# A change to a kernel

A Trainium2 kernel in raw Bass. Each change is traced through the code before it is run; then its result is given, and at the end why.

## The inputs

From the reference program:

~~~python
kernel_name = 'mk_gnn_preln_d4_gnn_r8_d888a6'
~~~

The reference program's inputs, by name, type and shape:

~~~text
x: float32 [6250, 256]
src: int32 [106250]
dst: int32 [106250]
edge_attr_64: float32 [106250, 64]
edge_weight: float32 [106250]
L0_gnn_fw1: float32 [256, 64]
L0_gnn_fb1: float32 [256]
L0_gnn_fw2: float32 [256, 256]
L0_gnn_fb2: float32 [256]
L0_gnn_w1: float32 [256, 256]
L0_gnn_w2: float32 [256, 256]
L0_gnn_b2: float32 [256]
L0_gnn_w3: float32 [256, 256]
L0_gnn_b3: float32 [256]
L1_gnn_W0: float32 [256, 256]
L1_gnn_att_src0: float32 [1, 8, 32]
L1_gnn_att_dst0: float32 [1, 8, 32]
L1_gnn_b0: float32 [256]
L1_gnn_W1: float32 [64, 256]
L1_gnn_att_src1: float32 [1, 1, 64]
L1_gnn_att_dst1: float32 [1, 1, 64]
L1_gnn_b1: float32 [64]
L2_gnn_W: float32 [256, 256]
L2_gnn_b: float32 [256]
L3_gnn_W1: float32 [256, 64]
L3_gnn_b1: float32 [64]
L3_gnn_g1: float32 [64]
L3_gnn_be1: float32 [64]
L3_gnn_W2: float32 [64, 2]
L3_gnn_b2: float32 [2]
L3_gnn_g2: float32 [2]
L3_gnn_be2: float32 [2]
L3_gnn_Wd: float32 [2, 256]
L3_gnn_bd: float32 [256]
~~~

## The kernel

This version passes the check below. Parts that the changes do not touch are left out, as marked.

~~~python
from contextlib import ExitStack, contextmanager
import concourse.bass as bass
from concourse import mybir
F32 = mybir.dt.float32
I32 = mybir.dt.int32
U32 = mybir.dt.uint32
U8 = mybir.dt.uint8
ALU = mybir.AluOpType
ACT = mybir.ActivationFunctionType
AX = mybir.AxisListType
P = 128
N = 6250
# ... lines 13 to 15 left out
PLANES = KH + 1
TILES = 832
GT = 4
GROUPS = TILES // GT
NB = 4
ITERS = GROUPS // NB
CT = 4
CN = CT * P
# ... lines 24 to 41 left out
SEG = GT * NB
BANKS = ((0, 512), (512, 1024))
INPUTS = {
    "x": ([NP, D], F32), "src_cols": ([P, TILES], I32), "dst_cols": ([P, TILES], I32),
    "src_runs": ([P, TILES], I32), "dst_flat": ([1, TILES * P + 2], I32),
    "prev_cols": ([P, TILES], I32), "next_cols": ([P, TILES], I32), "ew_cols": ([P, TILES], F32),
# ... lines 48 to 72 left out
class Phase:
# ... lines 74 to 82 left out
    def sb(self, name, shape, dtype=F32):
        return self.stack.enter_context(self.nc.sbuf_tensor(f"{self.tag}_{name}", shape, dtype))
    def ps(self, name, cols, rows=P):
        return self.stack.enter_context(self.nc.psum_tensor(f"{self.tag}_{name}", [rows, cols], F32))
# ... lines 87 to 99 left out
def on_all(ap, n, rows=P):
    return ap.rearrange("(a n) -> a n", a=1).broadcast_to([rows, n])
def node_rows(ap, c):
    return ap[bass.ds(c * CN, CN), :].rearrange("(t p) n -> p t n", p=P)
class Chunk:
    def __init__(self, base, pairs=None):
        self.p = base % 2
        self.n = base if pairs is None else pairs * 2 + base
        self.k = base // 2 if pairs is None else pairs + base // 2
def staggered(eng, step, lag, count=CHUNKS, peel=PEEL):
    def outside(s):
        step(lambda j: Chunk(s - j) if 0 <= s - j < count else None)
    for s in range(peel):
        outside(s)
    with eng.Fori(0, (count - peel) // 2) as pairs:
        for q in range(2):
            step(lambda j: Chunk(peel + q - j, pairs))
    for s in range(count, count + lag):
        outside(s)
class Norm:
    def __init__(self, ph, shared):
        self.ph, self.nc, self.shared = ph, ph.nc, shared
        pair = lambda name, shape: [ph.sb(f"{name}{p}", shape) for p in range(2)]
        self.X = pair("X", [P, CT, D])
        self.norm = pair("norm", [P, CT, D])
        self.hT = pair("hT", [P, KH, CN])
        self.stats = pair("stats", [P, CT, 6])
        self.mv = pair("mv", [P, CT, 2])
        self.std = pair("std", [P, CT])
        self.rstd = pair("rstd", [P, CT])
# ... lines 130 to 183 left out
def wait_stored(eng, ph, stored, c, each=16):
# ... lines 185 to 191 left out
        last = nc.scalar.activation(flat[:, lo:hi], psO[c.p][:, lo:hi], ACT.Copy)
    last.then_inc(o_done, 1)
def store_out(nc, pool, ph, O, table, c, o_done, stored):
    hold(pool, ph, o_done, c.n + 3)
    pool.dma_start(node_rows(table, c.n), O[c.p][:, :, :]).then_inc(stored[c.p], 16)
# ... lines 197 to 205 left out
def constants(nc, dram, sh):
    with Phase(nc, "const") as ph:
        iota_i = ph.sb("iota_i", [P, P], I32)
        base_b = ph.sb("base_b", [P, TILES], I32)
        part_i, pair_i = ph.sb("part_i", [P, 1], I32), ph.sb("pair_i", [P, 1], I32)
# ... lines 211 to 213 left out
        with nc.Block() as block:
# ... lines 215 to 231 left out
            def _(dve):
                nc.vector.memset(sh["ones"][:, :], 1.0)
# ... lines 234 to 239 left out
                nc.vector.tensor_copy(sh["pair"][:, :], pair_i[:, :])
                dve.wait_ge(loaded, 48)
                nc.vector.tensor_tensor(sh["rel"][:, :], sh["dst_sb"][:, :], base_b[:, :],
                                        ALU.subtract).then_inc(rel_done, 1)
                dve.wait_ge(rel_done, 2)
def embed0(nc, dram, sh):
    with Phase(nc, "n0") as ph:
        nm = Norm(ph, sh)
        w = ph.sb("w", [P, KH, D])
        O = pair_of(ph, "O", [P, CT, D])
        psO = psum_pair(ph, "psO")
        w_in = ph.sem("w_in")
        x_in = [ph.sem(f"x_in{p}") for p in range(2)]
        stored = [ph.sem(f"stored{p}") for p in range(2)]
        mm_done = ph.sem("mm_done", 2)
        o_done = ph.sem("o_done", 2)
        ph.begin()
        with nc.Block() as block:
            @block.sync
            def _(sp):
                sp.dma_start(w[:, :, :], by_half(dram["w1_t"])).then_inc(w_in, 16)
                def step(at):
                    c = at(0)
                    hold(sp, ph, nm.norm_done, c.n + 1)
                    sp.dma_start(nm.X[c.p][:, :, :], node_rows(dram["x"], c.n)).then_inc(x_in[c.p], 16)
                staggered(sp, step, 0)
            @block.gpsimd
            def _(pool):
                staggered(pool, lambda at: store_out(nc, pool, ph, O, dram["tab0"], at(0), o_done, stored), 0)
                all_stored(pool, stored)
            @block.vector
            def _(dve):
                def step(at):
                    if at(0):
                        dve.wait_ge(x_in[at(0).p], at(0).k * 16 + 16)
                        nm.statistics(dve, at(0))
                    if at(1):
                        nm.normalize(dve, at(1))
                staggered(dve, step, 1)
            @block.scalar
            def _(act):
                act.preload_act_table_set(EXP_LN)
                def step(at):
                    if at(0):
                        nm.deviations(act, at(0))
                    if at(2):
                        copy_out(nc, act, ph, O, psO, at(2), mm_done, stored, o_done)
                    if at(1):
                        nm.relu(act, at(1), mm_done)
                staggered(act, step, 2)
            @block.tensor
            def _(pe):
                pe.wait_ge(w_in, 16)
                def step(at):
                    if at(0):
                        nm.transpose(pe, at(0))
                    if at(1):
                        c = at(1)
                        pe.wait_ge(nm.hT_done, c.n + 3)
                        pe.wait_ge(o_done, c.n + 1)
                        project(nc, psO[c.p], nm.hT[c.p], w).then_inc(mm_done, 1)
                staggered(pe, step, 1)
def gather_all(nc, pool, ph, sh, table, rows, idx, used, per, idx_done, gathered):
    def indices(it, q):
        nc.gpsimd.tensor_copy(idx[q][:, :], sh["src_sb"][:, bass.ds(it * SEG, SEG)]).then_inc(idx_done, 1)
# ... lines 305 to 325 stand in the diff
        if coef is None:
            last = nc.vector.tensor_scalar(sel[:, t, :], sh["iota"][:, :], col, None, ALU.is_equal)
        else:
            last = nc.vector.tensor_scalar(sel[:, t, :], sh["iota"][:, :], col,
                                           coef[:, bass.ds(g * GT + t, 1)], ALU.is_equal, ALU.mult)
    return last
def window_bases(eng, regs, sh, g):
    eng.load(regs, sh["dst_sb"][0:1, bass.ds(g * GT, GT)])
    return [eng.snap(r, min_val=0, max_val=PAD_DST) for r in regs]
class WindowBases:
    def __init__(self, eng, sh, tag, lag):
        self.eng, self.sh, self.lag, self.body = eng, sh, lag, None
        self.regs = [eng.alloc_register(f"{tag}_base{t}") for t in range(NB * GT)]
    def step(self, it, b, first):
        if first:
            return None if b < self.lag else self.group(b - self.lag)
        if b == 0:
            self.body = self.load(it * (NB * GT) - self.lag * GT, NB * GT)
        return self.body[b * GT:(b + 1) * GT]
    def group(self, g):
        return self.load(g * GT, GT)
    def load(self, tile, n):
        self.eng.load(self.regs[:n], self.sh["dst_sb"][0:1, bass.ds(tile, n)])
        return [self.eng.snap(r, min_val=0, max_val=PAD_DST) for r in self.regs[:n]]
def back(it, b, n):
    return (it, b - n) if b >= n else (it - 1, b - n + NB)
def skewed(eng, step, tail):
    for b in range(NB):
        step(0, b, True)
    with eng.Fori(1, ITERS) as it:
        for b in range(NB):
            step(it, b, False)
    tail(ITERS - 1)
def edges_schnet(nc, dram, sh, acc):
    with Phase(nc, "l0") as ph:
        edge = [ph.sb(f"edge{i}", [P, GT * P]) for i in range(2)]
        fw1 = ph.sb("fw1", [P, D])
        fw2 = ph.sb("fw2", [P, KH, D])
        fb1 = ph.sb("fb1", [P, KH])
        fb2 = ph.sb("fb2", [P, D])
        cut = ph.sb("cut", [P, TILES])
        cut_i = ph.sb("cut_i", [P, TILES], I32)
        cut_f = ph.sb("cut_f", [P, TILES])
        half_pi = ph.sb("half_pi", [P, 1])
        rows = [ph.sb(f"rows{i}", [P, GT, D]) for i in range(NB)]
        idx = [ph.sb(f"idx{i}", [P, SEG], I32) for i in range(2)]
        sel = [ph.sb(f"sel{i}", [P, GT, P]) for i in range(NB)]
        mag = [ph.sb(f"mag{i}", [P, KH, GT * P]) for i in range(2)]
        pos = [ph.sb(f"pos{i}", [P, KH, GT * P]) for i in range(2)]
        ssp = [ph.sb(f"ssp{i}", [P, KH, GT * P]) for i in range(2)]
        msg = [ph.sb(f"msg{i}", [P, GT, D]) for i in range(2)]
        psz = ph.ps("psz", 2 * KH * 512)
        psw = ph.ps("psw", 1024)
        psa = ph.ps("psa", 1024)
        S = ph.sem
        w_in, cut_sem, setup, bias_mm = S("w_in"), S("cut"), S("setup"), S("bias_mm")
        edge_in = [S("edge_in0"), S("edge_in1")]
        gathered = [S(f"gathered{i}") for i in range(NB)]
        idx_done = S("idx_done")
        z_done = S("z_done", 3)
        z_free = S("z_free", 2)
        mag_done, exp_done, ln_done = S("mag_done"), S("exp_done"), S("ln_done")
        ssp_done = S("ssp_done", 2)
        w_done = S("w_done", 4)
        biased = S("biased")
        msg_done = S("msg_done", 2 * NB)
        sel_done = S("sel_done")
        win_done = S("win_done", 2 * NB)
        added = S("added", GT)
        ph.begin()
        with nc.Block() as block:
            @block.sync
            def _(sp):
# ... lines 399 to 404 left out
                with sp.Fori(0, ITERS) as it:
# ... lines 406 to 410 left out
            def _(pool):
                gather_all(nc, pool, ph, sh, dram["tab0"], rows, idx, msg_done, 2, idx_done, gathered)
            @block.scalar
            def _(act):
# ... lines 415 to 418 left out
                with act.Fori(0, ITERS) as it:
# ... lines 420 to 438 left out
            def _(dve):
# ... lines 440 to 457 left out
                def select(it, b, t):
                    g = it * NB + b
                    if t == 0:
                        dve.wait_ge(win_done, 2 * g + 2)
                    ins = nc.vector.tensor_scalar(sel[b][:, t, :], sh["iota"][:, :], sh["rel"][:, bass.ds(g * GT + t, 1)],
                                                  cut[:, bass.ds(g * GT + t, 1)], ALU.is_equal, ALU.mult)
                    if t == GT - 1:
                        ins.then_inc(sel_done, 1)
                def bias(it, b, h):
                    g = it * NB + b
                    dve.wait_ge(w_done, 2 * g + h + 5)
                    if h == 0:
                        dve.wait_ge(win_done, 2 * g + 6)
# ... lines 471 to 473 left out
                def message(it, b, h):
                    g = it * NB + b
                    if h == 0:
                        dve.wait_ge(gathered[b], it * 64 + 64)
                    m = msg[b % 2][:, 2 * h:2 * h + 2, :]
                    dve.wait_ge(biased, 2 * g + h + 3)
                    nc.vector.tensor_tensor(m, m, rows[b][:, 2 * h:2 * h + 2, :], ALU.mult).then_inc(msg_done, 1)
                def add(it, b, bases, t):
                    g = it * NB + b
                    if t % 2 == 0:
                        dve.wait_ge(win_done, 2 * g + t // 2 + 2 * NB + 1)
                    dve.wait_ge(added, GT * g + t + GT)
                    a = acc[:, :, bass.ds(bases[t], P)]
                    nc.vector.tensor_tensor(a, a, psa[:, t * D:(t + 1) * D].rearrange("p (k r) -> p k r", k=KH),
                                            ALU.add).then_inc(added, 1)
# ... lines 489 to 531 left out
            def _(pe):
                pe.wait_ge(w_in, 96)
                for k in range(KH):
                    last = nc.tensor.matmul(psw[:, 0:D], sh["ones"][:, :], fw2[:, k, :], start=(k == 0), stop=(k == KH - 1))
# ... lines 536 to 558 left out
                def windows(it, b):
                    g = it * NB + b
                    pe.wait_ge(sel_done, g + 1)
                    for h in range(2):
                        pe.wait_ge(msg_done, 2 * g + h + 2 * NB + 1)
                        pe.wait_ge(added, GT * g + 2 * h + 2)
                        for t in (2 * h, 2 * h + 1):
                            for k in range(KH):
                                last = nc.tensor.matmul(psa[:, t * D + k * P:t * D + (k + 1) * P],
                                                        msg[b % 2][:, t, k * P:(k + 1) * P], sel[b][:, t, :],
                                                        start=True, stop=True)
                        last.then_inc(win_done, 1)
                def step(it, b, first):
# ... lines 572 to 575 left out
                    if not first or b >= 3:
                        windows(*back(it, b, 3))
                def tail(it):
                    filters(it, NB - 2)
                    windows(it, NB - 3)
                    filters(it, NB - 1)
                    windows(it, NB - 2)
                    windows(it, NB - 1)
                skewed(pe, step, tail)
def nodes_schnet(nc, dram, sh, acc):
    with Phase(nc, "n1") as ph:
# ... lines 587 to 597 left out
        S = ph.sem
# ... lines 599 to 612 left out
        with nc.Block() as block:
            @block.sync
            def _(sp):
# ... lines 616 to 622 left out
                for h in range(HEADS):
                    p = (h * HID) % P
                    for j, name in enumerate(("att_src", "att_dst")):
# ... lines 626 to 719 left out
            def _(pe):
                pe.wait_ge(w_in, 16 * 22)
                for k in range(KH):
                    last = nc.tensor.matmul(psO[0][:, 0:D], sh["ones"][:, :], w3[:, k, :], start=(k == 0), stop=(k == KH - 1))
# ... lines 724 to 765 left out
def edges_max(nc, dram, sh, a_src, seg_max):
    SH = SEG * HEADS
    with Phase(nc, "mx") as ph:
        prev_c, next_c = ph.sb("prev_c", [P, TILES], I32), ph.sb("next_c", [P, TILES], I32)
        last_b = ph.sb("last_b", [P, TILES], I32)
        pen = [ph.sb(f"pen{i}", [P, TILES]) for i in range(2)]
        out_seg = [ph.sb(f"out_seg{i}", [P, TILES]) for i in range(2)]
        slot = [ph.sb(f"slot{i}", [P, SEG, HEADS]) for i in range(2)]
        idx = [ph.sb(f"idx{i}", [P, SEG // 2], I32) for i in range(2)]
        pen_x = ph.sb("pen_x", [P, 2, SEG, HEADS])
# ... lines 776 to 778 left out
        ends = ph.sb("ends", [P, 2, ITERS])
        row = {n: ph.sb(f"row_{n}", [HEADS, TILES], I32) for n in ("first", "last", "prev", "next")}
# ... lines 781 to 788 left out
        part = ph.sb("part", [P, TILES], I32)
# ... lines 790 to 795 left out
        S = ph.sem
# ... lines 797 to 803 left out
        filled = S("filled")
        gathered = [S("gathered0"), S("gathered1")]
# ... lines 806 to 816 left out
        with nc.Block() as block:
# ... lines 818 to 837 left out
            def _(pool):
                with pool.Fori(0, ITERS // 2) as i2:
                    for q in range(2):
# ... lines 841 to 843 left out
                        nc.gpsimd.tensor_copy(idx[q][:, :], sh["src_sb"][:, bass.ds(it * SEG, SEG // 2)]).then_inc(idx_done, 1)
                        hold(pool, ph, idx_done, it + 1)
                        for t in range(SEG // 2):
                            nc.gpsimd.indirect_dma_start(
                                out=slot[q][:, t, :], out_offset=None, in_=dram["tab_as"][:, :],
                                in_offset=bass.IndirectOffsetOnAxis(ap=idx[q][:, t:t + 1].bitcast(U32), axis=0),
                            ).then_inc(gathered[q], 16)
            @block.scalar
            def _(act):
                act.wait_ge(link, 4)
                def penalties(c):
                    act.wait_ge(scan_done, c.n + 1)
                    for w in range(2):
                        last = nc.scalar.activation(
                            pen_x[:, w, :, :], pen[w][:, bass.ds(c.n * SEG, SEG)].unsqueeze(2)
                            .to_broadcast([P, SEG, HEADS]), ACT.Copy)
# ... lines 860 to 869 left out
                def keep_values(c):
                    act.wait_ge(gathered[c.p], (c.k + 1) * (8 * SEG))
                    act.wait_ge(filled, c.n * 2 + 2)
# ... lines 873 to 885 left out
                staggered(act, step, 1, ITERS, 2)
            @block.vector
            def _(dve):
# ... lines 889 to 906 left out
                def one_hots(c):
                    for u in range(2):
                        dve.wait_ge(st_ps, c.n * 2 + u + 1)
                        for t in range(GT):
                            tile = c.n * SEG + (SEG // 2 + u * GT + t)
# ... lines 912 to 914 left out
                def fill(c, u):
                    first = c.n * (2 * GT) + u * GT
                    for t in range(GT):
                        dve.wait_ge(looked, first + (t + 1 + 2 * GT))
                        tile = c.n * SEG + (SEG // 2 + u * GT + t)
# ... lines 920 to 927 left out
                    at_slot = SEG // 2 + u * GT
                    nc.vector.tensor_reduce(slot[c.p][:, at_slot:at_slot + GT, :].rearrange("p t h -> p (t h)"),
                                            own[:, :, :, :].rearrange("p t h i -> p (t h) i"),
                                            mybir.AxisListType.X, ALU.add).then_inc(filled, 1)
                    dve.wait_ge(filled, c.n * 2 + u + 1)
# ... lines 933 to 956 left out
                staggered(dve, step, 2, ITERS, 2)
# ... lines 958 to 963 left out
                for w in range(2):
                    dve.wait_ge(ends_ps, w + 1)
                    for k in range(2):
                        half = slice(k * SEG // 2, (k + 1) * SEG // 2)
                        last = nc.vector.tensor_copy(
                            tile_max[:, w, :].rearrange("h (b t) -> h t b", t=SEG)[:, half, :],
                            ps[0:HEADS, 512 + k * 512:512 + k * 512 + SEG // 2 * ITERS].rearrange("h (t b) -> h t b", b=ITERS))
# ... lines 971 to 980 left out
                dve.wait_ge(kept, ITERS + 1)
# ... lines 982 to 989 left out
            def _(pe):
# ... lines 991 to 1003 left out
                def look_up(c, u, tiles):
                    pe.wait_ge(st_done, c.n * 2 + u + 2)
                    for t in tiles:
# ... lines 1007 to 1009 left out
                def values(c):
                    pe.wait_ge(gathered[c.p], (c.k + 1) * (8 * SEG))
                    pe.wait_ge(filled, c.n * 2 + 2)
# ... lines 1013 to 1034 left out
                staggered(pe, step, 1, ITERS, 2)
                pe.wait_ge(ends_done, 2 * ITERS + 2)
                pe.wait_ge(kept, ITERS + 1)
                pe.wait_ge(pent_done, ITERS)
                for w in range(2):
                    if w == 1:
                        pe.wait_ge(ends_in, 1)
                    for t in range(SEG):
                        col = 512 + t // (SEG // 2) * 512 + t % (SEG // 2) * ITERS
                        last = nc.tensor.matmul(ps[0:HEADS, col:col + ITERS], sh["ident"][:, t * HEADS:(t + 1) * HEADS],
                                                ends[:, w, :], start=True, stop=True)
                    last.then_inc(ends_ps, 1)
def edges_gat(nc, dram, sh, a_src, seg_max, acc):
    W2 = 2 * HEADS
    with Phase(nc, "l1") as ph:
        next_c = ph.sb("next_c", [P, TILES], I32)
        is_last = ph.sb("is_last", [P, TILES])
        rows = [ph.sb(f"rows{i}", [P, GT, D]) for i in range(NB)]
        idx = [ph.sb(f"idx{i}", [P, SEG], I32) for i in range(2)]
        sel = [ph.sb(f"sel{i}", [P, GT, P]) for i in range(NB)]
# ... lines 1055 to 1062 left out
        psa = ph.ps("psa", 2 * PLANES * 512)
        S = ph.sem
        loaded, setup = S("loaded"), S("setup")
        gathered = [S(f"gathered{i}") for i in range(NB)]
        win_in = [S(f"win_in{i}") for i in range(NB)]
        idx_done, sel_done = S("idx_done"), S("sel_done")
# ... lines 1069 to 1075 left out
        win_done = S("win_done", NB)
        added = S("added", 2 * GT)
        ph.begin()
        with nc.Block() as block:
            @block.sync
            def _(sp):
                sp.dma_start(next_c[:, :], dram["next_cols"][:, :]).then_inc(loaded, 16)
                regs = [sp.alloc_register(f"l1_row{t}") for t in range(GT)]
                with sp.Fori(0, ITERS) as it:
                    for b in range(NB):
                        g = it * NB + b
                        hold(sp, ph, exp_in, g + 1)
                        for t, base in enumerate(window_bases(sp, regs, sh, g)):
                            sp.dma_start(win[b][:, t, :], dram["att_tab"][bass.ds(base, P), :]).then_inc(win_in[b], 16)
            @block.gpsimd
            def _(pool):
                gather_all(nc, pool, ph, sh, dram["tab1"], rows, idx, win_done, 1, idx_done, gathered)
            @block.scalar
            def _(act):
# ... lines 1095 to 1100 left out
                def weights(it, b):
                    g = it * NB + b
                    act.wait_ge(logits, g + 3)
                    act.wait_ge(win_done, g + 1)
# ... lines 1105 to 1111 left out
            def _(dve):
# ... lines 1113 to 1119 left out
                def select(it, b, t):
                    g = it * NB + b
                    if t == 0:
                        dve.wait_ge(win_done, g + 1)
                    ins = nc.vector.tensor_scalar(sel[b][:, t, :], sh["iota"][:, :], sh["rel"][:, bass.ds(g * GT + t, 1)],
                                                  None, ALU.is_equal)
                    if t == GT - 1:
                        ins.then_inc(sel_done, 1)
                def logits_of(it, b, step):
# ... lines 1129 to 1145 left out
                    else:
                        dve.wait_ge(link, g * 3 + 4)
                        dve.wait_ge(win_done, g + 1)
# ... lines 1149 to 1152 left out
                def message(it, b, t):
                    if t == 0:
                        dve.wait_ge(gathered[b], it * 64 + 64)
                        dve.wait_ge(w_done, it * NB + b + 1)
                    m = rows[b][:, t, :].rearrange("p (h n) -> p h n", n=HID)
# ... lines 1158 to 1161 left out
                def add(it, b, bases, t):
                    g = it * NB + b
                    if t == 0:
                        dve.wait_ge(win_done, g + NB + 1)
                    dve.wait_ge(added, GT * g + t + 2 * GT)
                    a = acc[:, :, bass.ds(bases[t], P)]
                    half = psa[:, (b % 2) * PLANES * 512:(b % 2 + 1) * PLANES * 512]
                    nc.vector.tensor_tensor(a, a, half.rearrange("p (k c) -> p k c", c=512)[:, :, t * P:(t + 1) * P],
                                            ALU.add).then_inc(added, 1)
# ... lines 1171 to 1195 left out
            def _(pe):
                def transpose(it, b):
                    g = it * NB + b
                    pe.wait_ge(sel_done, g + 1)
                    pe.wait_ge(st_done, g + 1)
                    for t in range(GT):
                        last = nc.tensor.transpose(pst[:, t * P:(t + 1) * P], sel[b][:, t, :], sh["ident"][:, :])
                    last.then_inc(st_ps, 1)
                def expand(it, b):
# ... lines 1205 to 1208 left out
                    for t in range(GT):
                        col = (b % 2) * GT * W2 + t * W2
                        last = nc.tensor.matmul(pse[:, col:col + W2], sel_t[b % 2][:, t, :], win[b][:, t, :],
                                                start=True, stop=True)
                    last.then_inc(exp_in, 1)
                def windows(it, b):
                    g = it * NB + b
                    pe.wait_ge(msg_done, g + 1)
                    pe.wait_ge(added, GT * (g + 1))
                    for t in range(GT):
                        for k in range(PLANES):
                            col = ((b % 2) * PLANES + k) * 512 + t * P
                            left = rows[b][:, t, k * P:(k + 1) * P] if k < KH else wx[b][:, t, :]
                            last = nc.tensor.matmul(psa[:, col:col + P], left, sel[b][:, t, :], start=True, stop=True)
                    last.then_inc(win_done, 1)
                def step(it, b, first):
# ... lines 1225 to 1227 left out
                    if not first or b >= 2:
                        windows(*back(it, b, 2))
                def tail(it):
                    expand(it, 3)
                    windows(it, 2)
                    windows(it, 3)
                skewed(pe, step, tail)
def nodes_gat(nc, dram, sh, acc):
    W2 = 2 * HEADS
    with Phase(nc, "n2") as ph:
# ... lines 1238 to 1246 left out
        S = ph.sem
# ... lines 1248 to 1257 left out
        with nc.Block() as block:
# ... lines 1259 to 1338 left out
                    ch = Chain(dve, link_a, c.n * 3)
                    dd = nm.psT[c.p][:, 0:CT * W2].rearrange("p (t n) -> p t n", n=W2)
                    flat = H[c.p][:, :, :].rearrange("p t n -> p (t n)")
                    heads = H[c.p][:, :, :].rearrange("p t (h n) -> p (t h) n", n=HID)
                    dve.wait_ge(w_done, c.n + 1)
                    ch.link(nc.vector.scalar_tensor_tensor(out=den[c.p][:, :, :], in0=dd[:, :, 0:HEADS], scalar=1e-16,
                                                           in1=self_w[c.p][:, :, :], op0=ALU.add, op1=ALU.add))
                    ch.link(nc.vector.reciprocal(den[c.p][:, :, :], den[c.p][:, :, :]))
                    dve.wait_ge(h_in[c.p], c.k * 16 + 16)
                    ch.link(nc.vector.tensor_tensor(heads, heads, self_w[c.p][:, :, :].rearrange("p t h -> p (t h)")
                                                    .unsqueeze(2).to_broadcast([P, CT * HEADS, HID]), ALU.mult))
                    for lo, hi in BANKS:
                        last = nc.vector.tensor_tensor(flat[:, lo:hi], flat[:, lo:hi], psO[c.p][:, lo:hi], ALU.add)
                    last.then_inc(link_h, 1)
                    dve.wait_ge(link_h, 2 * c.n + 1)
                    nc.vector.tensor_tensor(heads, heads, den[c.p][:, :, :].rearrange("p t h -> p (t h)")
                                            .unsqueeze(2).to_broadcast([P, CT * HEADS, HID]), ALU.mult).then_inc(link_h, 1)
                def residual(c):
                    dve.wait_ge(exp_done, c.n + 1)
                    nc.vector.scalar_tensor_tensor(out=H[c.p][:, :, :], in0=H[c.p][:, :, :], scalar=0.0,
                                                   in1=neg[c.p][:, :, :], op0=ALU.max, op1=ALU.add).then_inc(link_x, 1)
                    dve.wait_ge(link_x, c.n + 1)
                    dve.wait_ge(x_in[c.p], c.k * 16 + 16)
                    nc.vector.scalar_tensor_tensor(out=nm.X[c.p][:, :, :], in0=H[c.p][:, :, :], scalar=-1.0,
                                                   in1=nm.X[c.p][:, :, :], op0=ALU.add, op1=ALU.add).then_inc(x_done, 1)
                    dve.wait_ge(x_done, c.n + 1)
                    nm.statistics(dve, c)
                def step(at):
                    if at(0):
                        own_logit(at(0))
                    if at(1):
                        residual(at(1))
                    if at(0):
                        attention(at(0))
                    if at(1):
                        nm.normalize(dve, at(1))
                staggered(dve, step, 1)
            @block.tensor
            def _(pe):
                pe.wait_ge(w_in, 48)
                def unstage(c):
                    pe.wait_ge(staged, c.n + 1)
                    pe.wait_ge(o_done, c.n + 1)
                    pe.wait_ge(nm.hT_done, c.n + 1)
                    for t in range(CT):
                        for k in range(KH):
                            col = t * D + k * P
                            nc.tensor.transpose(psO[c.p][:, col:col + P], stage[c.p][:, k, t * P:(t + 1) * P],
                                                sh["ident"][:, :])
                    for t in range(CT):
                        last = nc.tensor.transpose(nm.psT[c.p][:, t * W2:(t + 1) * W2],
                                                   stage_d[c.p][:, t * P:(t + 1) * P], sh["ident"][0:W2, 0:W2])
                    last.then_inc(back_done, 1)
                def table(c):
                    pe.wait_ge(nm.hT_done, c.n + 3)
                    project(nc, psO[c.p], nm.hT[c.p], w).then_inc(mm_done, 1)
                def step(at):
                    if at(0):
                        unstage(at(0))
                    if at(1):
                        nm.transpose(pe, at(1))
                        table(at(1))
                staggered(pe, step, 1)
def edges_rows(nc, dram, sh, tag, table, width, acc, count=None, split=False):
    blocks = [(0, P), (P, P)] if width == D else [(0, width)]
# ... lines 1404 to 1411 stand in the diff
            low_b, high_b = ph.sb("low_b", [P, TILES], U8), ph.sb("high_b", [P, TILES], U8)
            runs_in, bytes_done, bytes_out = ph.sem("runs_in"), ph.sem("bytes_done"), ph.sem("bytes_out")
# ... lines 1414 to 1423 stand in the diff
        with nc.Block() as block:
            if split:
                @block.sync
                def _(sp):
                    sp.dma_start(runs[:, :], dram["src_runs"][:, :]).then_inc(runs_in, 16)
                    for i, (name, part) in enumerate((("lo_row", low_b), ("hi_row", high_b))):
                        sp.wait_ge(bytes_done, i + 3)
                        sp.dma_start(dram[name].rearrange("a (p n) -> (a p) n", p=P), part[:, :]).then_inc(bytes_out, 16)
                    sp.wait_ge(bytes_out, 32)
            @block.gpsimd
            def _(pool):
                gather_all(nc, pool, ph, sh, table, rows, idx, win_done, 1, idx_done, gathered)
            @block.vector
            def _(dve):
                regs = [dve.alloc_register(f"{tag}_base{t}") for t in range(GT)]
                if split:
                    dve.wait_ge(runs_in, 16)
                    nc.vector.tensor_scalar(low[:, :], runs[:, :], P - 1, None, ALU.bitwise_and).then_inc(bytes_done, 1)
                    nc.vector.tensor_scalar(high[:, :], runs[:, :], 7, None, ALU.logical_shift_right).then_inc(bytes_done, 1)
                    dve.wait_ge(bytes_done, 2)
                    nc.vector.tensor_copy(low_b[:, :], low[:, :]).then_inc(bytes_done, 1)
                    nc.vector.tensor_copy(high_b[:, :], high[:, :]).then_inc(bytes_done, 1)
                if count is not None:
                    nc.vector.memset(count[:, :], 0.0)
                    nc.vector.memset(acc[:, :, :], 0.0).then_inc(cleared, 1)
# ... lines 1449 to 1460 stand in the diff
                        if width == D:
                            a = acc[:, :, bass.ds(bases[t], P)]
                            p = psa[:, col:col + wide].rearrange("p (k r) -> p k r", k=KH)
                        else:
                            a = acc[:, bass.ds(bases[t], P)]
                            p = psa[0:rows_n, col:col + wide]
                        nc.vector.tensor_tensor(a, a, p, ALU.add).then_inc(added, 1)
                        if count is not None:
                            a = count[:, bass.ds(bases[t], P)]
                            col = ((b % 2) * GT + t) * P
                            nc.vector.tensor_tensor(a, a, psc[:, col:col + P], ALU.add).then_inc(added, 1)
                def step(it, b, first):
                    select(it, b)
                    if not first or b >= 1:
                        add(*back(it, b, 1))
# ... lines 1476 to 1497 stand in the diff
        w = ph.sb("w", [P, KH, H3])
        deg_c = ph.sb("deg_c", [P, NT])
        dinv_b = ph.sb("dinv_b", [P, NT, H3])
        inv, dinv_c = ph.sb("inv", [P, NT]), ph.sb("dinv_c", [P, NT])
        upto, runs, ends = ph.sb("upto", [P, P]), ph.sb("runs", [P, NT]), ph.sb("ends", [P, NT])
        stage = pair_of(ph, "stage", [P, KH, CN])
        O = pair_of(ph, "O", [P, CT, H3])
        psO = psum_pair(ph, "psO")
        S = ph.sem
        w_in, deg_out, deg_in, staged, back_done, cols_done, rooted, cols_in, spread, roots, x_done = (S(s) for s in (
            "w_in", "deg_out", "deg_in", "staged", "back_done", "cols_done", "rooted", "cols_in", "spread", "roots", "x_done"))
        counted = S("counted")
        x_in = [S(f"x_in{p}") for p in range(2)]
        x_stored, o_stored = ([S(f"{n}{p}") for p in range(2)] for n in ("x_stored", "o_stored"))
        mm_done = S("mm_done", 2)
        o_done = S("o_done", 2)
        ph.begin()
        with nc.Block() as block:
            @block.sync
            def _(sp):
                sp.dma_start(w[:, :, :], by_half(dram["gcn_w1"])).then_inc(w_in, 16)
                sp.dma_start(dram["deg_row"][:, :], deg[0:1, 0:NP]).then_inc(deg_out, 16)
                sp.wait_ge(deg_out, 16)
                with nc.allow_non_contiguous_dma(reason="one degree for each partition and node tile"):
                    sp.dma_start(deg_c[:, :], dram["deg_row"].rearrange("a (t p) -> p (a t)", p=P)).then_inc(deg_in, 16)
                def step(at):
                    if at(0):
                        c = at(0)
                        hold(sp, ph, nm.norm_done, c.n + 1)
                        wait_stored(sp, ph, x_stored, c)
                        sp.dma_start(nm.X[c.p][:, :, :], node_rows(dram["x2"], c.n)).then_inc(x_in[c.p], 16)
                    if at(1):
                        c = at(1)
                        hold(sp, ph, x_done, c.n + 1)
                        sp.dma_start(node_rows(dram["x3"], c.n), nm.X[c.p][:, :, :]).then_inc(x_stored[c.p], 16)
                staggered(sp, step, 1)
                all_stored(sp, x_stored)
            @block.gpsimd
            def _(pool):
                staggered(pool, lambda at: store_out(nc, pool, ph, O, dram["tab3"], at(0), o_done, o_stored), 0)
                all_stored(pool, o_stored)
            @block.scalar
            def _(act):
                act.wait_ge(deg_in, 16)
                nc.scalar.activation(dinv_c[:, :], deg_c[:, :], ACT.Sqrt, bias=sh["ones"][:, 0:1]).then_inc(rooted, 1)
                act.wait_ge(rooted, 1)
                act.preload_act_table_set(EXP_LN)
                act.wait_ge(deg_out, 16)
                for c in range(CHUNKS):
                    act.wait_ge(spread, c + 1)
                    nc.scalar.activation(deg[0:H3, c * CN:(c + 1) * CN], psO[c % 2][0:H3, 0:CN], ACT.Copy).then_inc(roots, 1)
                def step(at):
                    if at(0):
                        c = at(0)
                        if not (isinstance(c.n, int) and c.n < 2):
                            act.wait_ge(back_done, c.n - 1)
                        for k in range(KH):
                            last = nc.scalar.activation(stage[c.p][:, k, :], acc[:, k, bass.ds(c.n * CN, CN)], ACT.Copy)
                        last.then_inc(staged, 1)
                    if at(1):
                        nm.relu(act, at(1), mm_done)
                    if at(0):
                        nm.deviations(act, at(0))
                staggered(act, step, 1)
            @block.vector
            def _(dve):
# ... lines 1564 to 1571 left out
                ch.link(nc.vector.tensor_tensor_scan(runs[:, :], sh["ones"][:, 0:NT], psO[0][:, 512 + NT:512 + 2 * NT], -1.0,
# ... lines 1573 to 1590 left out
                def scaled(c):
                    dve.wait_ge(mm_done, c.n + 3)
                    wait_stored(dve, ph, o_stored, c)
                    col = bass.ds(c.n * CN, CN)
                    nc.vector.tensor_tensor(acc3[:, col], psO[c.p][0:H3, 512:512 + CN], deg[0:H3, col], ALU.mult)
# ... lines 1596 to 1606 left out
            def _(pe):
# ... lines 1608 to 1611 left out
                nc.tensor.matmul(psO[0][:, 512 + NT:512 + 2 * NT], sh["ones"][:, :], deg_c[:, :],
# ... lines 1613 to 1622 left out
                def unstage(c):
                    pe.wait_ge(staged, c.n + 1)
                    pe.wait_ge(o_done, c.n + 1)
                    for t in range(CT):
                        for k in range(KH):
                            col = t * D + k * P
                            last = nc.tensor.transpose(psO[c.p][:, col:col + P], stage[c.p][:, k, t * P:(t + 1) * P],
# ... lines 1630 to 1649 left out
def batch_norm(nc, dve, ch, acc, dinv, bias, gamma, beta, stats, mv, shift, std_in, std_out, rows):
    ch.link(nc.vector.tensor_tensor(acc[:, 0:NP], acc[:, 0:NP], dinv[0:rows, 0:NP], ALU.mult))
    ch.link(nc.vector.tensor_scalar(acc[:, 0:NP], acc[:, 0:NP], bias, None, ALU.add))
    for i, lo in enumerate(range(0, N, FMAX)):
        last = nc.vector.bn_stats(stats[:, i, :], acc[:, lo:min(lo + FMAX, N)])
# ... lines 1655 to 1661 left out
def nodes_gcn(nc, dram, sh, dinv, acc3, acc4):
    with Phase(nc, "n4") as ph:
# ... lines 1664 to 1669 left out
        HC = CN // 2
        S = ph.sem
# ... lines 1672 to 1676 left out
        with nc.Block() as block:
            @block.sync
            def _(sp):
                sp.dma_start(w2[:, :], dram["gcn_w2"][:, :]).then_inc(w_in, 16)
                for j, name in enumerate(("gcn_b1", "gcn_g1", "gcn_be1")):
                    sp.dma_start(par[:, j:j + 1], dram[name].rearrange("(p a) -> p a", a=1)).then_inc(w_in, 16)
            @block.scalar
            def _(act):
# ... lines 1685 to 1687 left out
                with act.Fori(0, CHUNKS) as c:
# ... lines 1689 to 1693 left out
            def _(dve):
# ... lines 1695 to 1698 left out
                with dve.Fori(0, CHUNKS) as c:
                    for h in range(2):
                        dve.wait_ge(mm_done, c * 2 + h + 3)
                        col = bass.ds(c * CN + h * HC, HC)
                        nc.vector.tensor_tensor(acc4[:, col], ps[0:OC, h * 512:h * 512 + HC], dinv[0:OC, col],
                                                ALU.mult).then_inc(o_done, 1)
            @block.tensor
            def _(pe):
                pe.wait_ge(w_in, 64)
                with pe.Fori(0, CHUNKS) as c:
# ... lines 1709 to 1713 left out
def edges_pairs(nc, dram, sh, acc4, last_edge, has):
    W = NT * OC
    SP_N = SEG * P
# ... lines 1717 to 1721 left out
    with Phase(nc, "l4") as ph:
# ... lines 1723 to 1730 left out
        dst_l, prev_l = ph.sb("dst_l", [P, BANKS4, RUN], I32), ph.sb("prev_l", [P, BANKS4, RUN], I32)
# ... lines 1732 to 1738 left out
        first_r, prev_r, last_r = (ph.sb(n, [OC, BANKS4 * LANES], I32) for n in ("first_r", "prev_r", "last_r"))
# ... lines 1740 to 1746 left out
        S = ph.sem
# ... lines 1748 to 1758 left out
        with nc.Block() as block:
            @block.sync
            def _(sp):
# ... lines 1762 to 1784 left out
                with sp.Fori(1, ITERS // 2) as pair:
                    for q in range(2):
                        load(pair * 2 + q, q)
# ... lines 1788 to 1796 left out
            def _(pool):
                pool.wait_ge(stored, 16 * BANKS4)
                for t in range(NT):
# ... lines 1800 to 1802 left out
                    nc.gpsimd.indirect_dma_start(
                        out=node[:, t, :], out_offset=None, in_=dram["sums"][:, :],
# ... lines 1805 to 1807 left out
            def _(act):
# ... lines 1809 to 1814 left out
                with act.Fori(0, ITERS // 2) as pair:
                    for q in range(2):
                        it = pair * 2 + q
                        act.wait_ge(bytes_in[q], pair * 32 + 32)
# ... lines 1819 to 1830 left out
            def _(dve):
# ... lines 1832 to 1851 left out
                def one_hot(q, pair):
                    b = NB - 1
                    it = pair * 2 + q
                    dve.wait_ge(bytes_in[q], pair * 32 + 32)
# ... lines 1856 to 1858 left out
                def mask(q, pair, b):
                    g = (pair * 2 + q) * NB + b
                    dve.wait_ge(looked, g + 1 + NB)
                    if b == 0:
                        dve.wait_ge(reduced, pair * 2 + q + 1)
                    nc.vector.scalar_tensor_tensor(out=own[q * NB + b][:, :], in0=hi_b[q][:, b * RUN:(b + 1) * RUN],
                                                   scalar=sh["pair"][:, 0:1], in1=psg[:, b * RUN:(b + 1) * RUN],
                                                   op0=ALU.is_equal, op1=ALU.mult).then_inc(masked, 1)
                with dve.Fori(0, ITERS // 2) as pair:
                    for q in range(2):
                        one_hot(q, pair)
                        for b in range(NB):
                            mask(q, pair, b)
# ... lines 1872 to 1876 left out
                dve.wait_ge(reduced, ITERS + 2)
# ... lines 1878 to 1909 left out
            def _(pe):
# ... lines 1911 to 1924 left out
                def reduce(it):
                    bank, k = it // KQ, it % KQ
                    pe.wait_ge(masked, (it + 1) * NB + 2 * NB)
                    for j in range(NB):
                        last = nc.tensor.matmul(psv[j * Q:(j + 1) * Q, bank * RUN:(bank + 1) * RUN],
                                                pick[:, KQ - 1 - k:KQ - 1 - k + OC * KQ], own[it % 2 * NB + j][:, :],
                                                start=(k == 0), stop=(k == KQ - 1 or it == ITERS - 1))
                    last.then_inc(reduced, 1)
                for it in range(ITERS):
# ... lines 1934 to 1937 left out
                reduce(ITERS - 1)
# ... lines 1939 to 1962 left out
def nodes_out(nc, dram, sh, dinv, acc4):
    with Phase(nc, "n5") as ph:
# ... lines 1965 to 1972 left out
        S = ph.sem
# ... lines 1974 to 1981 left out
        with nc.Block() as block:
            @block.sync
            def _(sp):
                sp.dma_start(wd[:, :], dram["gcn_wd"][:, :]).then_inc(w_in, 16)
                sp.dma_start(bd[:, :], on_all(dram["gcn_bd"], D)).then_inc(w_in, 16)
                for j, name in enumerate(("gcn_b2", "gcn_g2", "gcn_be2")):
# ... lines 1988 to 2042 left out
def bass_gnn_stack(nc, dram):
    with ExitStack() as ctx:
        def keep(name, shape, dtype=F32):
            return ctx.enter_context(nc.sbuf_tensor(name, shape, dtype))
        sh = {"ident": keep("ident", [P, P]), "iota": keep("iota", [P, P]), "ones": keep("ones", [P, P]),
              "eps": keep("eps", [P, 1]), "part": keep("part", [P, 1]), "pair": keep("pair", [P, 1]), "src_sb": keep("src_sb", [P, TILES], I32),
              "dst_sb": keep("dst_sb", [P, TILES], I32), "rel": keep("rel", [P, TILES])}
# ... lines 2050 to 2060 left out
        with nc.sbuf_tensor("deg", [P, NW], F32) as deg, nc.sbuf_tensor("acc3", [H3, NW], F32) as acc3, \
                nc.sbuf_tensor("last_edge", [P, NT], I32) as last_edge, nc.sbuf_tensor("has", [P, NT], F32) as has:
# ... lines 2063 to 2070 left out
def layout(i):
    import numpy as np
    def padded(a, rows, value=0):
        out = np.full((rows, *a.shape[1:]), value, a.dtype)
# ... lines 2075 to 2114 left out
~~~

## The check

Each version is built for the chip and then run in the instruction-level simulator with its race detector on. The run must end, and the outputs must be finite and agree with the reference within bounds. A version can fail by a data race, a semaphore race, a deadlock, NaN or inf, wrong values, a read of memory that it has not written, or a refusal by the build. The simulator fills memory that was never written with NaN and refuses most reads of bytes that still belong to an earlier tile. The race detector takes semaphore waits and drains, with what follows from them, as order. Queue order serves between TensorE's matmuls and transposes, except in the row-tile case below; on another engine it does not order a compute instruction's write after an earlier compute instruction's read, whatever the distance. It also counts as data races, when nothing orders them, two engines on one PSUM bank and 32-partition quadrant, reads included; two matmuls from different row tiles of one tiling mode into one bank and quadrant; and two Pool instructions in which different Q7 cores both read or both write the same 16 partitions, the cores being counted from each operand's start partition. A wait on an engine's compute instruction covers its earlier compute instructions. Most reads of SBUF or PSUM bytes last written under another tensor's name are refused, padding included.

## Change 1, to the kernel above

~~~diff
--- before.py
+++ after.py
@@ -305,21 +305,23 @@
     def tiles(it, q, more):
         hold(pool, ph, idx_done, it + 1)
         for b in range(NB):
+            r = (q * NB + b) % len(rows)
             hold(pool, ph, used, (it * NB + b) * per + per)
             if b == NB - 1 and more:
-                indices(it + 1, 1 - q)
+                indices(it + 1, (q + 1) % len(idx))
             for t in range(GT):
                 j = b * GT + t
                 nc.gpsimd.indirect_dma_start(
-                    out=rows[b][:, t, :], out_offset=None, in_=table[:, :],
+                    out=rows[r][:, t, :], out_offset=None, in_=table[:, :],
                     in_offset=bass.IndirectOffsetOnAxis(ap=idx[q][:, j:j + 1].bitcast(U32), axis=0),
-                ).then_inc(gathered[b], 16)
+                ).then_inc(gathered[r], 16)
+    turns = len(idx)
     indices(0, 0)
-    with pool.Fori(0, ITERS // 2 - 1) as pair:
-        for q in range(2):
-            tiles(pair * 2 + q, q, True)
-    for q in range(2):
-        tiles(ITERS - 2 + q, q, q == 0)
+    with pool.Fori(0, ITERS // turns - 1) as turn:
+        for q in range(turns):
+            tiles(turn * turns + q, q, True)
+    for q in range(turns):
+        tiles(ITERS - turns + q, q, q < turns - 1)
 def select_group(nc, sel, sh, g, coef=None):
     for t in range(GT):
         col = sh["rel"][:, bass.ds(g * GT + t, 1)]
@@ -1404,8 +1406,8 @@
     wide = len(blocks) * P
     rows_n = min(width, P)
     with Phase(nc, tag) as ph:
-        rows = [ph.sb(f"rows{i}", [P, GT, width]) for i in range(NB)]
-        idx = [ph.sb(f"idx{i}", [P, SEG], I32) for i in range(2)]
+        rows = [ph.sb(f"rows{i}", [P, GT, width]) for i in range(2 * NB)]
+        idx = [ph.sb(f"idx{i}", [P, SEG], I32) for i in range(4)]
         sel = [ph.sb(f"sel{i}", [P, GT, P]) for i in range(NB)]
         if split:
             runs, low, high = (ph.sb(n, [P, TILES], I32) for n in ("runs", "low", "high"))
@@ -1414,10 +1416,10 @@
         psa = ph.ps("psa", 2 * GT * wide)
         psc = ph.ps("psc", 2 * GT * P)
         S = ph.sem
-        gathered = [S(f"gathered{i}") for i in range(NB)]
+        gathered = [S(f"gathered{i}") for i in range(2 * NB)]
         idx_done, sel_done = S("idx_done"), S("sel_done")
         cleared = S("cleared")
-        win_done = S("win_done", NB)
+        win_done = S("win_done", 2 * NB)
         adds = 1 if count is None else 2
         added = S("added", 2 * GT * adds)
         ph.begin()
@@ -1449,12 +1451,12 @@
                     dve.wait_ge(cleared, 1)
                 def select(it, b):
                     g = it * NB + b
-                    dve.wait_ge(win_done, g + 1)
+                    dve.wait_ge(win_done, g + NB + 1)
                     select_group(nc, sel[b], sh, g).then_inc(sel_done, 1)
                 def add(it, b):
                     g = it * NB + b
                     bases = window_bases(dve, regs, sh, g)
-                    dve.wait_ge(win_done, g + NB + 1)
+                    dve.wait_ge(win_done, g + 2 * NB + 1)
                     for t in range(GT):
                         dve.wait_ge(added, adds * (GT * g + t + 2 * GT))
                         col = ((b % 2) * GT + t) * wide
@@ -1476,22 +1478,25 @@
                 skewed(dve, step, lambda it: add(it, NB - 1))
             @block.tensor
             def _(pe):
-                with pe.Fori(0, ITERS) as it:
-                    for b in range(NB):
-                        g = it * NB + b
-                        pe.wait_ge(sel_done, g + 1)
-                        pe.wait_ge(gathered[b], it * 64 + 64)
-                        pe.wait_ge(added, adds * GT * (g + 1))
-                        for t in range(GT):
-                            for k, (f, n) in enumerate(blocks):
-                                col = ((b % 2) * GT + t) * wide + k * P
-                                last = nc.tensor.matmul(psa[0:n, col:col + P], rows[b][:, t, f:f + n], sel[b][:, t, :],
-                                                        start=True, stop=True)
-                            if count is not None:
-                                col = ((b % 2) * GT + t) * P
-                                last = nc.tensor.matmul(psc[:, col:col + P], sh["ones"][:, :], sel[b][:, t, :],
-                                                        start=True, stop=True)
-                        last.then_inc(win_done, 1)
+                def windows(it, b, r, filled):
+                    g = it * NB + b
+                    pe.wait_ge(sel_done, g + 1)
+                    pe.wait_ge(gathered[r], filled)
+                    pe.wait_ge(added, adds * GT * (g + 1))
+                    for t in range(GT):
+                        for k, (f, n) in enumerate(blocks):
+                            col = ((b % 2) * GT + t) * wide + k * P
+                            last = nc.tensor.matmul(psa[0:n, col:col + P], rows[r][:, t, f:f + n], sel[b][:, t, :],
+                                                    start=True, stop=True)
+                        if count is not None:
+                            col = ((b % 2) * GT + t) * P
+                            last = nc.tensor.matmul(psc[:, col:col + P], sh["ones"][:, :], sel[b][:, t, :],
+                                                    start=True, stop=True)
+                    last.then_inc(win_done, 1)
+                with pe.Fori(0, ITERS // 2) as pair:
+                    for q in range(2):
+                        for b in range(NB):
+                            windows(pair * 2 + q, b, q * NB + b, pair * 64 + 64)
 def nodes_mean(nc, dram, sh, acc, deg, acc3, last_edge, has):
     with Phase(nc, "n3") as ph:
         nm = Norm(ph, sh)
~~~

### Trace

1. The diff, in order.
- `tiles` in `gather_all`: adds `r = (q * NB + b) % len(rows)`. The destination becomes `rows[r]`, the semaphore becomes `gathered[r]`, and the next index slot becomes `(q + 1) % len(idx)`.
- Loop of `gather_all`: `turns = len(idx)` replaces the fixed 2, in both the Fori and the tail.
- `edges_rows` buffers: `rows` goes from 4 to 8 and `idx` from 2 to 4. `gathered` goes from 4 to 8 semaphores, and the initial value of `win_done` from 4 to 8.
- `edges_rows` DVE: `select` waits `g + NB + 1` and `add` waits `g + 2 * NB + 1`.
- `edges_rows` PE: a `windows` helper reads `rows[r]`, inside a Fori of `ITERS // 2` with two unrolled halves.

2. Constants: `GROUPS = 832 // 4 = 208`, `ITERS = 52`, `SEG = 16`. Does the shared helper change for the two callers that keep 4 rows and 2 idx (`edges_schnet`, `edges_gat`)? With `len(rows)` 4, r is b for q = 0 and (4 + b) % 4 = b for q = 1. `(q + 1) % 2` equals `1 - q`. The Fori count is 26 - 1 = 25, the tail is its 50 and 51, and `more` is `q < 1`, the same as `q == 0`. These two callers issue the same instructions as before.

3. Does the new loop cover every iteration in `edges_rows`? turns = 4, so the Fori runs 52 // 4 - 1 = 12 trips. Turn 0 gives its 0..3, turn 5 gives 20..23, and turn 11 gives 44..47. The tail gives 48..51, with `more` true for 48, 49 and 50 and false for 51. The last index read is `ds(51 * 16, 16)`, columns 816..831 of 832. All 52 iterations appear once.

4. Do producer and consumer agree on the slot? On Pool, q = 0 gives r 0..3, q = 1 gives 4..7, q = 2 gives 8..11 mod 8 = 0..3, and q = 3 gives 4..7. So r is (it % 2) * 4 + b. On PE, `windows(pair * 2 + q, b, q * NB + b, ...)` gives the same slot. At it = 22, b = 1 (g = 89), Pool has q = 2 and r = 9 % 8 = 1; PE has pair 11, q = 0 and r = 1. They match.

5. Is `gathered[r]` counted correctly? Each group adds 4 * 16 = 64 to its own slot. Slot 1 is filled by g = 1, 9, 17, ..., so after g = 89 it holds 12 * 64 = 768, and PE waits 11 * 64 + 64 = 768. The last pair waits 25 * 64 + 64 = 1664, which is 26 fills. A wait could be met by a later fill only if two fills of one slot were in flight. The Trainium skill's DMA page warns that shared semaphores in flight mix engine completions. Here the next fill of the slot is held until the window has finished, as step 6 shows. Within one fill the wait asks for the whole sum, so no partial count can meet it.

6. Reuse of `rows[r]`: Pool holds `used >= g + 1`, with 8 initial. Taking the second argument of `ph.sem` as the initial value agrees with `store_out`, where `o_done` starts at 2 and the wait is `c.n + 3`. For g = 0..7 the hold is met at once. For g = 8 it needs 9, so window 0 must be complete; that window read slot 0. For g = 89 it needs 90, so 82 windows are complete, 0..81, and 81 is the earlier user of slot 1. For g = 207 it needs windows 0..199. The increment sits on the last matmul of a window, and matmuls complete in program order by the TensorE page of the Trainium skill, so all reads of the slot are covered.

7. Does the deeper lead leave an idx buffer being overwritten while gathers still read it? At b = 3 of iteration it, the hold is `it * 4 + 4`, so `it * 4 - 4` windows are complete: groups 0..it * 4 - 5, through the end of iteration it - 2. `indices(it + 1, (q + 1) % 4)` overwrites the buffer of iteration it - 3. At it = 3 the hold of 16 gives windows 0..7 complete, and idx[0] was used by groups 0..3. At it = 22 iterations through 20 are complete and iteration 19's buffer is overwritten. Every window waited on its gathers, so their index reads have finished. With two idx buffers this lead would have been short by one iteration; four leave one spare.

8. Are the new indices visible before the gather? One increment of `idx_done` per copy, and `tiles(it)` holds for it + 1. The copies issued by then are 0..it, so the sum is it + 1 and copy it + 1 comes only after that hold. For it = 51, 52 increments exist. The order is complete and no other increment can meet the wait.

9. `sel` still has four buffers. `select` waits `g + 5` with 8 initial, hence g - 3 windows complete, 0..g - 4. The prior user of `sel[b]` is g - 4. At g = 4 the wait is 9 and window 0 is complete. The constant was shifted. `add` waits `g + 9`, so window g itself is complete: for g = 0, 9 - 8 = 1.

10. PSUM: `psa` and `psc` keep two halves, and `added >= adds * GT * (g + 1)` keeps its initial `2 * GT * adds`. For adds = 2 and g = 2 it needs 24, which is 16 plus the 8 adds of group 0, the last user of that half. Starts and banks do not change.

11. Cycle check: Pool at g = 8 needs window 0. Window 0 needs sel 0, gather 0 and the initial `added`. DVE does select g and then add g - 1. Select 4 needs window 0, already free of any later DVE work. Window 2 needs add 0, issued after select 1. At the tail, `add(51, 3)` waits 207 + 9 = 216 = 8 + 208. Nothing circles.

12. Build side. SBUF growth is at most 4 * 4 * D * 4 bytes plus 2 * 64. The PE slices `t * D + k * P` with two halves give D = 256, so 16384 + 128 = 16512 bytes per partition. The live set includes `acc` and `NW`, whose lines are left out, so no total can be formed. A rough sum with NW near 6800 and even three planes in `acc` is about 80 + 53 (deg, acc3) + 11 (kept) + 32 (rows) + 8 (sel) + 12 (split), about 196 KiB, under the roughly 208 KiB usable. Four more semaphores are minor. The names `rows4..7` are each filled by gathers before PE reads them, all GT planes, full width.

13. Weighing: the riskiest new access is the copy into `idx[(q + 1) % 4]` while Pool runs eight groups ahead. It closes by `hold(pool, ph, used, (it * NB + b) * per + per)` at b = 3. The `sel` reuse closes by `g + NB + 1`. The remaining doubt is the space total and the hidden body of `hold`. The forecast is a pass.

Verdict before the run: it passes the check (chance of passing: 92 in 100).

### Result

The version passed the check. It also gave the right result on a Trainium2 chip.

## Why change 1 passed

A near version failed with a data race:

~~~text
RaceCondition: Single-core race (core 0)
WRITE(l2_idx0) without proper synchronization with prior op READ(l2_idx0) that updates l2_gathered0 to 16, but this WRITE only waited on l2_gathered0 >= 0 since its last clear or decrement (311 increments before that are not counted).
Prior Instruction I-7077 :  PL DMACopy out=[dt.float32@l2_rows0_set:[[1024, 128], [1, 256]]] in=[dt.float32@tmp_tab2_set:[[256, 6656], [1, 256]], dt.uint32@l2_idx0_set:[[16, 128], [1, 1]], R[Pool_last_index_7075]] queue=qPoolDynamic mode=Copy oob_is_err=True cce_op=AluOpType.bypass single_packet=False ant_dge_precooked=False  update:S[l2_gathered0]+=16
[cut]
~~~

From that version to this one:

~~~diff
--- before.py
+++ after.py
@@ -309,5 +309,5 @@
             hold(pool, ph, used, (it * NB + b) * per + per)
             if b == NB - 1 and more:
-                indices(it + 1, 1 - q)
+                indices(it + 1, (q + 1) % len(idx))
             for t in range(GT):
                 j = b * GT + t
@@ -316,10 +316,11 @@
                     in_offset=bass.IndirectOffsetOnAxis(ap=idx[q][:, j:j + 1].bitcast(U32), axis=0),
                 ).then_inc(gathered[r], 16)
+    turns = len(idx)
     indices(0, 0)
-    with pool.Fori(0, ITERS // 2 - 1) as pair:
-        for q in range(2):
-            tiles(pair * 2 + q, q, True)
-    for q in range(2):
-        tiles(ITERS - 2 + q, q, q == 0)
+    with pool.Fori(0, ITERS // turns - 1) as turn:
+        for q in range(turns):
+            tiles(turn * turns + q, q, True)
+    for q in range(turns):
+        tiles(ITERS - turns + q, q, q < turns - 1)
 def select_group(nc, sel, sh, g, coef=None):
     for t in range(GT):
@@ -1407,5 +1408,5 @@
     with Phase(nc, tag) as ph:
         rows = [ph.sb(f"rows{i}", [P, GT, width]) for i in range(2 * NB)]
-        idx = [ph.sb(f"idx{i}", [P, SEG], I32) for i in range(2)]
+        idx = [ph.sb(f"idx{i}", [P, SEG], I32) for i in range(4)]
         sel = [ph.sb(f"sel{i}", [P, GT, P]) for i in range(NB)]
         if split:
~~~

The easiest place to break is the reuse of an index buffer. Each `indices(it + 1, ...)` copy rewrites a buffer that earlier indirect DMAs read. The order comes only from `hold(pool, ph, used, (it * NB + b) * per + per)`.

With `win_done` starting at 8, that hold at b = 3 asks for it * 4 + 4. It therefore proves windows only through iteration it - 2. The copy with four buffers overwrites the indices of iteration it - 3. Its gathers are covered, because each window waited for the full count on its `gathered[r]`.

The near version already had eight `rows` but two `idx` buffers and `1 - q`, so its copy overwrote the indices of iteration it - 1. At it = 1 the hold of 8 is met by the initial value, and nothing covers iteration 0's gathers. The message names the write of `l2_idx0` against I-7077, which reads it for `l2_rows0` and updates `l2_gathered0`, with a wait of only >= 0. The lines that differ, `(q + 1) % len(idx)`, `turns = len(idx)` and `range(4)`, remove this.

The kernel before the change held with two buffers because `win_done` started at 4, which proved windows through iteration it - 1. The deciding rule, that Pool's copy into an index buffer needs a wait covering the earlier gathers' read of it here, is in the message. The Trainium skill's DMA page likewise gives the completion semaphore as the ordering.

The trace in hindsight. The forecast was right. Step 7 decided it: the lead of eight proves iterations through it - 2, the copy overwrites it - 3, and two buffers would have been short by one iteration, which the near version's message bears out. Step 12's total of about 196 KiB rested on a guessed `NW` near 6800 and a guessed plane count; the pass settles that the build found space. The body of `hold` is left out, and the clean simulator run settles that doubt for the checker. The chip run gave the right result.

To carry over. When a ring of gather destinations is deepened by raising a semaphore's initial value, recount every other buffer guarded by the same hold, the index buffers the in-flight DMAs read above all, against the iteration the hold now proves finished.
